# A change to a kernel

A Trainium2 kernel in raw Bass. Each change is traced through the code before it is run; then its result is given, and at the end why.

## The inputs

From the reference program:

~~~python
kernel_name = 'mk_decoder_postln_d1_seqx_r4_0e3bf9'
~~~

The reference program's inputs, by name, type and shape:

~~~text
x: float32 [8, 112, 512]
ctx_512: float32 [8, 375, 128]
L0_attn_wq_down: float32 [384, 512]
L0_attn_wq_up: float32 [2048, 384]
L0_attn_wq_rope: float32 [1024, 384]
L0_attn_q_norm_w: float32 [384]
L0_attn_wkv_down: float32 [128, 512]
L0_attn_kv_norm_w: float32 [128]
L0_attn_wkv_up: float32 [4096, 128]
L0_attn_wk_rope: float32 [64, 512]
L0_attn_wo: float32 [512, 2048]
L0_xattn_Wq: float32 [512, 512]
L0_xattn_Wkv_expand: float32 [1024, 128]
L0_xattn_Wout: float32 [512, 512]
L0_ffn_gate_w: float32 [512, 16]
L0_ffn_gate_b: float32 [16]
L0_ffn_ew1: float32 [16, 512, 128]
L0_ffn_eb1: float32 [16, 128]
L0_ffn_ew2: float32 [16, 128, 512]
L0_ffn_eb2: float32 [16, 512]
L0_ffn_sw1: float32 [2, 512, 2048]
L0_ffn_sb1: float32 [2, 2048]
L0_ffn_sw2: float32 [2, 2048, 512]
L0_ffn_sb2: float32 [2, 512]
~~~

## The kernel

This version passes the check below. Parts that the changes do not touch are left out, as marked.

~~~python
from collections import namedtuple
from contextlib import ExitStack
import concourse.bass as bass
from concourse import mybir
ALU = mybir.AluOpType
ACT = mybir.ActivationFunctionType
AX = mybir.AxisListType.X
F32 = mybir.dt.float32
F32R = mybir.dt.float32r
BF16 = mybir.dt.bfloat16
I32 = mybir.dt.int32
P = 128
B, S, D = 8, 112, 512
CTX = 375
T = B * S
TT = T // P
HALF = T // 2
HB = B // 2
KD = D // P
NH = 16
GH = 4
NG = NH // GH
QR, LAT, DN, DR = 384, 128, 128, 64
KQ = QR // P
DXH = D // NH
E = 16
# ... lines 27 to 35 left out
A_ROPE, A_UP, A_K = 0, KQ * 256, KQ * 256 + GH * QR
A_SIZE = A_K + GH * LAT
B_V, B_O = 0, GH * LAT
B_SIZE = B_O + GH * D
A_PIECES = [(0, A_UP), (A_UP, A_UP + 1024), (A_UP + 1024, A_SIZE)]
B_PIECES = [(B_V, B_O), (B_O, B_O + 2 * D), (B_O + 2 * D, B_SIZE)]
# ... lines 42 to 51 left out
    half = gap // 2
# ... lines 53 to 66 left out
NEXT, LAST = "+", "!"
def weave(steps, pattern, wrap=False, **fill):
    order = []
    for b in steps:
        for entry in pattern:
            if isinstance(entry, str):
# ... lines 73 to 75 left out
            elif wrap and b - entry[1] >= B:
                order.append((NEXT, entry[0], b - entry[1] - B))
    return order
def group_of(item):
# ... lines 80 to 87 stand in the diff
    2: [("G", 3), (NEXT, "SA", 0), ("G", 4)],
    3: [("G", 5), ("B", 3), (NEXT, "SA", 1), (NEXT, "SA", 2), (NEXT, "E", 0), (NEXT, "O", 0)],
    4: [("W", 0), (NEXT, "A", 0), ("G", 6), (NEXT, "R", 0)],
    5: [("W", 1), (NEXT, "E", 1), ("G", 7)],
    6: [(NEXT, "A", 1), ("W", 2), (NEXT, "A", 2), (NEXT, "O", 1)],
    7: [(NEXT, "Q", 0, 0), ("W", 3), (NEXT, "R", 1)],
    8: [(LAST, "CX"), (LAST, "L"), (NEXT, "Q", 1, 0), ("W", 4), (LAST, "LN1", 0), (NEXT, "Q", 2, 0),
        (NEXT, "Q", 3, 0), (NEXT, "Q", 0, 1)],
    9: [(LAST, "U1", 0), (LAST, "U1", 1), (LAST, "U1", 2), (NEXT, "G", 0), ("W", 5), (LAST, "U1", 3),
        (LAST, "U1", 4), (NEXT, "SB", 0), (NEXT, "Q", 1, 1), ("W", 6), (LAST, "LN1", 1)]}
# ... lines 98 to 104 stand in the diff
X_START = [("V", 0), ("K", 0), ("Q", 0), ("U1", 5), ("U1", 6)]
_first = {2: [("K", 1), ("Q", 1)], 3: [("V", 1)]}
_fill = {
    4: [(NEXT, "L")],
    5: [("X",)],
    6: [(NEXT, "K", 0), (NEXT, "Q", 0)],
    7: [(NEXT, "V", 0), ("W", 0), (LAST, "G", 0)],
    8: [("W", 1), ("W", 2), (LAST, "F", 0)],
    9: [("W", 3), ("W", 4), (LAST, "LN2", 0)],
    10: [(LAST, "U2", 0), (LAST, "U2", 1), (LAST, "U2", 2), (NEXT, "K", 1), (NEXT, "Q", 1)],
# ... lines 115 to 122 left out
class Jobs:
    def __init__(self, first, pre, body, kinds):
        self.pre = [i for i in pre if i[0] in kinds]
        self.body = [i for i in body if group_of(i)[1][0] in kinds]
        self.last = [i for i in self.body if i[0] != NEXT]
        own = self.pre + self.last
        self.per = {k: sum(i[0] == k for i in own) for k in kinds}
        self.rank = {i: sum(j[0] == i[0] for j in own[:n]) for n, i in enumerate(own)}
        self.first = first
        self.end = first + len(self.pre) + len(self.body) * (NG - 1) + len(self.last)
    def count(self, item, g):
        return self.per[item[0]] * g + self.rank[item] + 1
    def base(self, g):
# ... lines 136 to 142 stand in the diff
        else:
            dg, prev = group_of([i for m, i in enumerate(self.body) if m % 2 == n][-1])
            dg -= 1
        return Place(n % 2, number + n, prev, self.count(prev, g + dg))
Place = namedtuple("Place", "bank number prev prev_count")
AJ = Jobs(0, ATT_PRE, ATT_PE, "AEOQGBW")
XJ = Jobs(AJ.end, X_PRE_PE, X_PE, "QKVW")
def turns(fori, jobs, pre, body, step, between=None):
    def run(order, places, g, number):
        for i in order:
            dg, item = group_of(i[1:] if i[0] == LAST else i)
            step(item, g + dg, jobs.place(places, i, g, number) if i in places else None)
    run(pre, jobs.pre, 0, jobs.first)
    if between:
        between()
    with fori(0, NG - 1) as g:
        run([i for i in body if i[0] != LAST], jobs.body, g, jobs.base(g))
    run([i for i in body if i[0] != NEXT], jobs.last, NG - 1, jobs.base(NG - 1))
def last_batch(tile):
    return (P * tile + P - 1) // S
def build(nc, d, rows_in, rows_out, out):
    with ExitStack() as ctx:
        def sb(name, shape, dt=F32, at=ctx):
            return at.enter_context(nc.sbuf_tensor(name, shape, dt))
        def pair(name, shape, at=ctx):
            return sb(name + "_hi", shape, F32R, at), sb(name + "_lo", shape, F32R, at)
        def sem(name):
            return ctx.enter_context(nc.semaphore(name))
# ... lines 171 to 176 stand in the diff
        stage = sb("stage", [P, A_SIZE])
        ws_hi, ws_lo = pair("ws", [P, GH * D])
        both = ctx.enter_context(ExitStack())
        identb = sb("identb", [P, S], BF16, at=both)
# ... lines 181 to 183 left out
        negmax = sb("negmax", [P, 2, GH], at=both)
        rowsum = sb("rowsum", [P, 2, GH], at=both)
        rowinv = sb("rowinv", [P, 2, GH], at=both)
        att = ExitStack()
# ... lines 188 to 198 stand in the diff
        rinv = sb("rinv", [P, B, 2], at=first)
        krt = sb("krt", [P, 2, HALF], at=first)
        maskf = sb("maskf", [P, S], at=first)
        first.close()
        wa_hi, wa_lo = pair("wa", [P, A_SIZE], att)
# ... lines 204 to 207 left out
        qr = sb("qr", [P, GH, T], F32R, att)
        ZT_hi, ZT_lo = pair("ZT", [P, GH, T], att)
        qkT_hi, qkT_lo = pair("qkT", [P, KQ + 1, T], att)
        kvN_hi, kvN_lo = pair("kvN", [P, B, LAT], att)
        kr_hi, kr_lo = pair("kr", [P, T], att)
        tab = sb("tab", [P, 4, S], at=att)
        sT = sb("sT", [P, 2, GH * S], at=att)
# ... lines 215 to 267 left out
        xo_ld, x2_ld, wk_ld, c_ld, acc_ld, st_ld, cx_ld, b_ld, zero_st, sc_st, out_st = map(
            sem, "xo_ld x2_ld wk_ld c_ld acc_ld st_ld cx_ld b_ld zero_st sc_st out_st".split())
        x_ld = [sem(f"x_ld{k}") for k in range(KD)]
        w_ld = [sem(f"w_ld{k}") for k in range(KD)]
        pack_ld = [sem(f"pack_ld{half}") for half in range(2)]
        f_ld = [sem(f"f_ld{i}") for i in range(2)]
        xs_ld = [sem(f"xs_ld{i}") for i in range(2)]
        wg_ld = [sem(f"wg_ld{i}") for i in range(2)]
        yb_st = [sem(f"yb_st{i}") for i in range(2)]
        yg_ld = [sem(f"yg_ld{i}") for i in range(4)]
        (const_done, in_hi, in_lo, down_done, sq_done, eps_done, root_done, rinv_done, nat_done,
         kvn_hi, kvn_lo, tr_done, tr_hi, tr_lo, kr_done, kr_mul, kr_rot, krh, krl) = map(sem, (
            "const_done in_hi in_lo down_done sq_done eps_done root_done rinv_done nat_done kvn_hi "
            "kvn_lo tr_done tr_hi tr_lo kr_done kr_mul kr_rot krh krl").split())
        (a_hi, a_lo, bw_hi, bw_lo, xl_hi, xl_lo, xo_hi, xo_lo) = map(
            sem, "a_hi a_lo bw_hi bw_lo xl_hi xl_lo xo_hi xo_lo".split())
        a_job_hi = {k: sem(f"att_{k}_hi") for k in "AQB"}
        a_free = {k: sem(f"att_{k}_free") for k in "AEOQGBW"}
        x_job_hi = {k: sem(f"x_{k}_hi") for k in "QKV"}
        x_free = {k: sem(f"x_{k}_free") for k in "QKVW"}
        (job_done, sc_done, max_done, exp_done, inv_done, norm_done, pt_done,
         pt_hi, pt_free, z_done, z_hi, z_free, rot_add, rot_hi, rot_lo) = map(sem, (
            "job_done sc_done max_done exp_done inv_done norm_done pt_done pt_hi "
# ... lines 291 to 296 stand in the diff
        (g_hi, g_lo, g_log, g_lg, g_done, g_step, g_exp, g_mix, g_tr, e_one, e_hi, e_lo) = map(sem, (
            "g_hi g_lo g_log g_lg g_done g_step g_exp g_mix g_tr e_one e_hi e_lo").split())
        (zero_set, cum_done, rank_done, slot_done, xt_done, xg_hi, xg_lo, rw_hi, rw_lo, hu_done, hs_done,
         hb_done, hb_split, yb_done, yb_copied, added) = map(sem, (
             "zero_set cum_done rank_done slot_done xt_done xg_hi xg_lo rw_hi rw_lo hu_done hs_done "
             "hb_done hb_split yb_done yb_copied added").split())
        def f32(ap):
            return ap.bitcast(F32)
        PASSES = 3
        def part_b(j, v_dst, o_dst):
            lo, hi = B_PIECES[j]
# ... lines 308 to 313 stand in the diff
        def _(sp):
            for k in range(KD):
                sp.dma_start(wd[:, k, 0:D], d["wdown"][:, k, 0:D]).then_inc(w_ld[k], 16)
                sp.dma_start(xT[:, k, 0:HALF], d["xT"][:, k, 0:HALF]).then_inc(x_ld[k], 16)
            sp.dma_start(xT[:, :, HALF:T], d["xT"][:, :, HALF:T]).then_inc(x2_ld, 16)
            sp.dma_start(wd[:, :, D:768], d["wdown"][:, :, D:768]).then_inc(wk_ld, 16)
            for dst, name in ((ident, "ident"), (maskf, "mask"), (wnorm, "wnorm")):
                sp.dma_start(dst[:, :], d[name]).then_inc(c_ld, 16)
            sp.dma_start(tab[:, :, :], d["tab"]).then_inc(c_ld, 16)
            sp.dma_start(stage[:, 0:A_SIZE], d["wa"][0, :, :]).then_inc(st_ld, 16)
            sp.dma_start(acc[:, :, :], d["xN"]).then_inc(acc_ld, 16)
            def pack(g, half):
                sp.wait_ge(rot_lo, 2 * g + half + 2)
                for part, src in enumerate((ro_hi, ro_lo)):
                    for o in range(2):
                        for h in range(GH):
                            row = 64 * part + 32 * o
                            sp.dma_start(
                                f32(qr[row:row + 32, h, half * HALF:(half + 1) * HALF]),
                                f32(src[32 * h:32 * h + 32, o, :])).then_inc(pack_ld[half], 16)
            def load_b(g):
                sp.wait_ge(a_lo, g * len(A_PIECES) + len(A_PIECES))
                sp.dma_start(stage[:, 0:B_SIZE], d["wb"][g, :, :]).then_inc(st_ld, 16)
            load_b(0)
            pack(0, 0)
            pack(0, 1)
            with sp.Fori(1, NG) as g:
                sp.wait_ge(bw_lo, g * len(B_PIECES))
                sp.dma_start(stage[:, 0:A_SIZE], d["wa"][g, :, :]).then_inc(st_ld, 16)
                load_b(g)
                pack(g, 0)
                pack(g, 1)
            sp.wait_ge(bw_lo, NG * len(B_PIECES))
            sp.dma_start(stage[:, 0:X_O], d["wx"][0, :, 0:X_O]).then_inc(st_ld, 16)
            sp.dma_start(stage[:, X_O:X_SIZE], d["wx"][0, :, X_O:X_SIZE]).then_inc(xo_ld, 16)
            sp.wait_ge(sc_done, B * NG)
            sp.dma_start(cx[:, :, :], d["ctxT"][:, :, 0:S]).then_inc(cx_ld, 16)
            with sp.Fori(1, NG) as g:
                sp.wait_ge(xl_lo, g)
                sp.dma_start(stage[:, 0:X_O], d["wx"][g, :, 0:X_O]).then_inc(st_ld, 16)
                sp.wait_ge(xo_lo, g)
                sp.dma_start(stage[:, X_O:X_SIZE], d["wx"][g, :, X_O:X_SIZE]).then_inc(xo_ld, 16)
                sp.wait_ge(zero_set, 1)
                for i in range(NZERO):
                    sp.dma_start(rows_in[i, g - 1, :, :], zero[:, :]).then_inc(zero_st, 16)
            sp.wait_ge(xo_lo, NG)
            with sp.Fori(0, 2 * NF) as i:
                for s in range(2):
                    sp.wait_ge(fw_lo, 2 * i + s + 1)
                    sp.dma_start(stage[:, s * ROW:(s + 1) * ROW], d["wf"][2 * i + s, :, :])\
                      .then_inc(f_ld[s], 16)
            for t in range(TT):
                sp.wait_ge(ln_out, 2 * TT + t + 1)
                sp.dma_start(out[:, t, :], acc2[:, t, :]).then_inc(out_st, 16)
            sp.wait_ge(out_st, 16 * TT)
        @block.gpsimd
        def _(pool):
            def normalise(base, g, b, per):
# ... lines 372 to 374 left out
                nc.gpsimd.tensor_tensor(p, p, rowinv[0:S, b % 2, :].unsqueeze(2).broadcast_to([S, GH, S]),
                                        ALU.mult).then_inc(norm_done, 1)
            def low_l(g):
                pool.wait_ge(xl_hi, g + 1)
# ... lines 379 to 388 stand in the diff
                    for k in "EO":
                        pool.wait_ge(a_free[k], AJ.count((k, j), g))
# ... lines 391 to 396 stand in the diff
                    if not isinstance(g, int):
                        pool.wait_ge(sc_done, B * g - B + HB * (j + 1))
                    nc.gpsimd.tensor_tensor(ro_lo[:, :, :], rt[:, :, :], f32(ro_hi[:, :, :]),
                                            ALU.subtract).then_inc(rot_lo, 1)
                elif kind == "N":
                    normalise(0, g, j, B)
                elif kind == "CX":
                    pool.wait_ge(cxs_hi, 1)
                    nc.gpsimd.tensor_tensor(cx_lo[:, :, :], cx[:, :, :], f32(cx_hi[:, :, :]), ALU.subtract)\
# ... lines 406 to 413 left out
            pool.wait_ge(a_free["W"], 1 + NG * TT)
# ... lines 415 to 422 left out
            def x_step(item, g, at):
                if item[0] == "N":
                    normalise(NG * B, g, item[1], B)
                elif item[0] == "X":
                    pool.wait_ge(xo_hi, g + 1)
                    nc.gpsimd.tensor_tensor(wx_lo[:, X_O:X_SIZE], stage[:, X_O:X_SIZE],
                                            f32(wx_hi[:, X_O:X_SIZE]), ALU.subtract).then_inc(xo_lo, 1)
# ... lines 430 to 473 left out
        def _(act):
            def copy(dst, src, **kw):
                return nc.scalar.activation(dst, src, ACT.Copy, **kw)
            for s_, n in ((exp_done, 2), (gelu_done, 3), (pack_ld[0], 16), (pack_ld[1], 16)):
                act.sem_inc(s_, n)
            for k in range(KD):
                act.wait_ge(w_ld[k], 16)
                copy(wd_hi[:, k, 0:D], wd[:, k, 0:D]).then_inc(in_hi, 1)
                act.wait_ge(x_ld[k], 16)
                copy(xT_hi[:, k, 0:HALF], xT[:, k, 0:HALF]).then_inc(in_hi, 1)
            act.wait_ge(x2_ld, 16)
            copy(xT_hi[:, :, HALF:T], xT[:, :, HALF:T]).then_inc(in_hi, 1)
            act.wait_ge(wk_ld, 16)
            copy(wd_hi[:, :, D:768], wd[:, :, D:768]).then_inc(in_hi, 1)
# ... lines 488 to 494 stand in the diff
                                         scale=float(QR) ** -0.5, accum_out=ss[0:S, b, 0:1])
                    nc.scalar.activation(junk[0:S, b, QR:QR + LAT], ps[0:S, b, QR:QR + LAT], ACT.Square,
                                         scale=float(LAT) ** -0.5, accum_out=ss[0:S, b, 1:2])\
                        .then_inc(sq_done, 1)
# ... lines 499 to 518 stand in the diff
                nc.scalar.activation(rstd[:, lo:hi], rstd[:, lo:hi], ACT.Sqrt).then_inc(ln_root, 1)
            def turned(i, t, dst):
                act.wait_ge(lt_done, TT * i + t + 1)
                copy(dst[:, :, t * P:(t + 1) * P],
                     ps[:, TURN_BANK[i][t], :].rearrange("p (c s) -> p c s", c=KD)).then_inc(lt_hi, 1)
            def split_l(g):
                act.wait_ge(st_ld, 32 * NG + 16 * g + 16)
                copy(wx_hi[:, 0:X_O], stage[:, 0:X_O]).then_inc(xl_hi, 1)
# ... lines 527 to 534 left out
            def transposed(m, b):
                act.wait_ge(pt_done, m + 1)
                copy(PT_hi[0:S, b % 2, :], ps[0:S, 2 + b % 2, 0:GH * S]).then_inc(pt_hi, 1)
            def att_step(item, g, at):
                kind, j = item[0], item[-1] if len(item) < 3 else item[1]
                if kind in ("A", "Q", "B"):
                    act.wait_ge(job_done, at.number + 1)
                    bank = ps[:, 6 + at.bank, :]
                    if kind == "A":
                        ins = copy(wa_hi[:, A_UP + j * D:A_UP + (j + 1) * D], bank, scale=ATT_SCALE)
                    elif kind == "B":
                        ins = copy(ws_hi[:, j * D:(j + 1) * D], bank)
# ... lines 547 to 552 stand in the diff
                elif kind == "R":
                    act.wait_ge(rot_add, 2 * g + j + 1)
                    act.wait_ge(pack_ld[1 - j], 16 + 256 * (g + j))
                    copy(ro_hi[:, :, :], rt[:, :, :]).then_inc(rot_hi, 1)
                elif kind == "SA":
                    lo, hi = A_PIECES[j]
                    act.wait_ge(st_ld, 32 * g + 16)
                    copy(wa_hi[:, lo:hi], stage[:, lo:hi]).then_inc(a_hi, 1)
                elif kind == "SB":
                    if j == 0:
                        act.wait_ge(st_ld, 32 * g + 32)
                        act.wait_ge(a_free["A"], AJ.count(("A", KQ - 1), g))
                    elif j == 1:
                        act.wait_ge(job_done, AJ.base(g))
                    copy(part_b(j, wa_hi, ws_hi), stage[:, slice(*B_PIECES[j])]).then_inc(bw_hi, 1)
# ... lines 568 to 571 left out
                elif kind == "Z":
                    act.wait_ge(z_done, B * g + j + 1)
                    copy(ZT_hi[:, :, j * S:(j + 1) * S],
                         ps[:, 4 + j % 2, 0:GH * S].rearrange("p (h s) -> p h s", h=GH))\
                        .then_inc(z_hi, 1)
                elif kind == "CX":
                    act.wait_ge(cx_ld, 16)
                    copy(cx_hi[:, :, :], cx[:, :, :]).then_inc(cxs_hi, 1)
                elif kind == "L":
                    split_l(0)
                elif kind == "LN1":
# ... lines 583 to 589 stand in the diff
                if kind == "L":
                    split_l(g)
                elif kind == "X":
                    act.wait_ge(xo_ld, 16 * g + 16)
                    act.wait_ge(x_free["W"], 1 + TT * g)
                    copy(wx_hi[:, X_O:X_SIZE], stage[:, X_O:X_SIZE]).then_inc(xo_hi, 1)
                elif kind in ("Q", "K", "V"):
                    act.wait_ge(job_done, at.number + 1)
                    bank = ps[:, 6 + at.bank, :]
                    if kind == "Q":
                        ins = copy(qx_hi[:, j * HALF:(j + 1) * HALF], bank[:, 0:HALF], scale=X_SCALE)
                    elif kind == "V":
                        ins = copy(vN_hi[0:S, HB * j:HB * j + HB, :],
                                   bank[0:S, :].rearrange("p (b v) -> p b v", b=HB))
# ... lines 604 to 630 left out
                elif kind == "G":
                    act.wait_ge(b_ld, 80)
                    copy(gw_hl[:, :, 0:E], gw[:, :, :]).then_inc(g_hi, 1)
                    copy(e2s[:, :], e2[:, :]).then_inc(e_hi, 1)
                    copy(trib[:, :], rt_c[:, R_TRI:R_TRI + P]).then_inc(g_hi, 1)
# ... lines 636 to 649 left out
            def block_step(kind, i):
                r = i % 2
                if kind == "T":
# ... lines 653 to 655 left out
                    copy(xg[:, r, :, 0, :], ps[:, 5, :].rearrange("p (k s) -> p k s", k=KD)).then_inc(xg_hi, 1)
                elif kind == "W":
# ... lines 658 to 660 left out
                    copy(wg_hi[:, r, :], wg[:, r, 0:CHUNK]).then_inc(rw_hi, 1)
# ... lines 662 to 668 left out
                elif kind == "Y":
# ... lines 670 to 672 left out
                    copy(yb[:, r, :], ps[:, 7, :]).then_inc(yb_copied, 1)
            w1_hi = ws_hi[:, :].rearrange("p (j n) -> p j n", j=FG)
            for n in range(NF):
                for k, unit in enumerate(UNITS):
# ... lines 677 to 689 left out
                    elif (n, k) == (1, 9):
                        act.wait_ge(g_tr, 1)
                        copy(cTs[:, 0:4 * P], ps[0:3 * BIAS, 6, :]).then_inc(e_hi, 1)
                        copy(cTs[:, 4 * P:T], ps[0:3 * BIAS, 7, 0:T - 4 * P]).then_inc(e_hi, 1)
# ... lines 694 to 699 left out
        def _(dve):
            def low(dst, src, hi, **kw):
                return nc.vector.tensor_tensor(dst, src, f32(hi), ALU.subtract)
            def low_scaled(dst, src, hi, scale):
                return nc.vector.scalar_tensor_tensor(dst, src, scale, f32(hi), ALU.mult, ALU.subtract)
            for s_, n in ((pt_free, 2), (z_free, 2), (fw_lo, 2), (h_lo_done, 4),
                          (y_free, 2), (a_free["W"], 1), (x_free["W"], 1)):
                dve.sem_inc(s_, n)
            for k in range(KD):
                dve.wait_ge(in_hi, 2 * k + 1)
                low(wd_lo[:, k, 0:D], wd[:, k, 0:D], wd_hi[:, k, 0:D]).then_inc(in_lo, 1)
                dve.wait_ge(in_hi, 2 * k + 2)
                low(xT_lo[:, k, 0:HALF], xT[:, k, 0:HALF], xT_hi[:, k, 0:HALF]).then_inc(in_lo, 1)
            dve.wait_ge(in_hi, 2 * KD + 1)
            low(xT_lo[:, :, HALF:T], xT[:, :, HALF:T], xT_hi[:, :, HALF:T]).then_inc(in_lo, 1)
# ... lines 715 to 727 stand in the diff
                        dve.wait_ge(tr_done, b - 3)
                        dve.wait_ge(kvn_hi, b - 3)
                    for q, (lo, hi) in enumerate(((0, QR), (QR, QR + LAT))):
                        ins = nc.vector.scalar_tensor_tensor(nat[0:S, b % 4, lo:hi], ps[0:S, b, lo:hi],
# ... lines 732 to 765 stand in the diff
                                        ps[0:S, b % 2, 0:GH * S].rearrange("p (h k) -> p h k", h=GH),
                                        AX, ALU.max, negate=True).then_inc(max_done, 1)
            def row_inverse(m, b):
                dve.wait_ge(exp_done, m + 3)
                nc.vector.reciprocal(rowinv[0:S, b % 2, :], rowsum[0:S, b % 2, :]).then_inc(inv_done, 1)
            def transposed(m, b):
                dve.wait_ge(pt_hi, m + 1)
                low(PT_lo[0:S, b % 2, :], ps[0:S, 2 + b % 2, 0:GH * S], PT_hi[0:S, b % 2, :])\
# ... lines 774 to 779 stand in the diff
                dve.wait_ge(free["W"], 1 + TT * (NG - 1) + t + 1)
                nc.vector.bn_stats(stats[:, t, :], acc[:, t, :]).then_inc(ln_stat, 1)
            def layernorm(i, r):
                lo, hi = LN_PARTS[r]
                dve.wait_ge(ln_stat, TT * i + hi)
                for t in range(lo, hi):
# ... lines 786 to 788 left out
                nc.vector.tensor_scalar(rstd[:, lo:hi], mv[:, lo:hi, 1], LN_EPS, None, ALU.add)\
                  .then_inc(ln_eps, 1)
                dve.wait_ge(ln_root, 2 * i + r + 1)
                nc.vector.reciprocal(rstd[:, lo:hi], rstd[:, lo:hi]).then_inc(ln_inv, 1)
                dve.wait_ge(ln_inv, 2 * i + r + 1)
                for t in range(lo, hi):
                    nc.vector.tensor_scalar(acc[:, t, :], acc[:, t, :], mv[:, t, 0:1], rstd[:, t:t + 1],
                                            ALU.subtract, ALU.mult).then_inc(ln_out, 1)
            def turned(i, t, dst, hi):
                dve.wait_ge(lt_hi, TT * i + t + 1)
                cols = slice(t * P, (t + 1) * P)
                low(dst[:, :, cols], ps[:, TURN_BANK[i][t], :].rearrange("p (c s) -> p c s", c=KD),
                    hi[:, :, cols]).then_inc(lt_lo, 1)
            def att_step(item, g, at):
                kind, j = item[0], item[-1] if len(item) < 3 else item[1]
                m = B * g + j if kind in ("S", "N", "T", "Z") else None
                if kind in ("A", "Q", "B"):
                    dve.wait_ge(a_job_hi[kind], AJ.count(item, g))
                    bank = ps[:, 6 + at.bank, :]
# ... lines 808 to 810 left out
                    elif kind == "B":
                        cols = slice(j * D, (j + 1) * D)
                        ins = low(ws_lo[:, cols], bank, ws_hi[:, cols])
                    else:
                        cols = slice(item[2] * HALF, (item[2] + 1) * HALF)
                        ins = low(qa_lo[:, j, cols], bank[:, 0:HALF], qa_hi[:, j, cols])
                    ins.then_inc(a_free[kind], 1)
                elif kind in "EO":
                    dst = rt if kind == "E" else ru
                    tabs = (0, 1) if kind == "E" else (1, 0)
                    dve.wait_ge(job_done, at.number + 1)
                    if kind == "E":
                        dve.wait_ge(rot_lo, 2 * g + j + 1)
                    for i in range(2):
                        ins = nc.vector.tensor_tensor(batches(dst[:, i, :]),
# ... lines 826 to 831 stand in the diff
                    low(wa_lo[:, lo:hi], stage[:, lo:hi], wa_hi[:, lo:hi]).then_inc(a_lo, 1)
                elif kind == "SB":
                    dve.wait_ge(bw_hi, len(B_PIECES) * g + j + 1)
                    low(part_b(j, wa_lo, ws_lo), stage[:, slice(*B_PIECES[j])],
                        part_b(j, wa_hi, ws_hi)).then_inc(bw_lo, 1)
# ... lines 837 to 842 left out
                elif kind == "Z":
                    dve.wait_ge(z_hi, m + 1)
                    cols = slice(j * S, (j + 1) * S)
                    low(ZT_lo[:, :, cols], ps[:, 4 + j % 2, 0:GH * S].rearrange("p (h s) -> p h s", h=GH),
                        ZT_hi[:, :, cols]).then_inc(z_free, 1)
                elif kind == "W":
                    add_output(at, j, a_free["W"])
                    if isinstance(g, int):
                        tile_stats(0, j, a_free)
                elif kind == "LN1":
# ... lines 853 to 859 stand in the diff
                if kind in ("Q", "K", "V"):
                    dve.wait_ge(x_job_hi[kind], XJ.count(item, g))
                    bank = ps[:, 6 + at.bank, :]
                    bs = slice(HB * j, HB * j + HB)
                    if kind == "Q":
                        cols = slice(j * HALF, (j + 1) * HALF)
                        ins = low_scaled(qx_lo[:, cols], bank[:, 0:HALF], qx_hi[:, cols], X_SCALE)
                    elif kind == "V":
                        ins = low(vN_lo[0:S, bs, :], bank[0:S, :].rearrange("p (b v) -> p b v", b=HB),
                                  vN_hi[0:S, bs, :])
                    else:
                        for h in range(GH):
                            r = slice(DXH * h, DXH * (h + 1))
                            ins = low(kb_lo[r, bs, h, :],
                                      bank[r, 0:HALF].rearrange("p (b s) -> p b s", b=HB),
# ... lines 875 to 899 left out
                elif kind == "F":
# ... lines 901 to 903 left out
                    low(ws_lo[:, cols], stage[:, j * ROW:j * ROW + CHUNK], ws_hi[:, cols]).then_inc(fw_lo, 1)
                elif kind == "G":
                    dve.wait_ge(g_hi, 1)
                    low(gw_hl[:, :, E:2 * E], gw[:, :, :], gw_hl[:, :, 0:E]).then_inc(g_lo, 1)
                    dve.wait_ge(e_hi, 1)
                    low(e2s[BIAS:2 * BIAS, :], e2[BIAS:2 * BIAS, :], e2s[BIAS:2 * BIAS, :]).then_inc(e_lo, 1)
# ... lines 910 to 943 left out
            def mixture():
# ... lines 945 to 947 left out
                V.tensor_tensor(mix3[:, :, :, 0:E], both_[:, :, :].unsqueeze(2).broadcast_to(thrice),
                                soft[:, :, :].unsqueeze(2).broadcast_to(thrice), ALU.mult).then_inc(g_mix, 1)
# ... lines 950 to 982 left out
            def up_half(n, j, half):
# ... lines 984 to 986 left out
                low(h_lo[:, j, cols], hf[:, q % 4, :], h_hi[:, j, cols]).then_inc(h_lo_done, 1)
# ... lines 988 to 994 left out
            def split_chunk(c, dst, hi):
                dve.wait_ge(fw_hi, c + 1)
                low(dst.rearrange("p j n -> p (j n)"), stage[:, (c % 2) * ROW:(c % 2) * ROW + CHUNK],
                    hi.rearrange("p j n -> p (j n)")).then_inc(fw_lo, 1)
            def block_step(kind, i):
# ... lines 1000 to 1004 left out
                elif kind == "W":
                    dve.wait_ge(rw_hi, i + 1)
                    V.tensor_copy(b1g[:, r:r + 1], wg[:, r, CHUNK:CHUNK + 1])
                    low(wg_lo[:, r, :], wg[:, r, 0:CHUNK], wg_hi[:, r, :]).then_inc(rw_lo, 1)
                elif kind == "H":
# ... lines 1010 to 1014 left out
                    low(hb_lo[:, r, :], hb[:, r, :], hb_hi[:, r, :]).then_inc(hb_split, 1)
            def final_tile(t):
# ... lines 1017 to 1021 left out
                V.tensor_scalar(rstd[:, t:t + 1], mv[:, t, 1:2], LN_EPS, None, ALU.add).then_inc(ln_eps, 1)
# ... lines 1023 to 1025 left out
                V.tensor_scalar(acc2[:, t, :], acc2[:, t, :], mv[:, t, 0:1], rstd[:, t:t + 1],
                                ALU.subtract, ALU.mult).then_inc(ln_out, 1)
            w1_hi, w1_lo = (x[:, :].rearrange("p (j n) -> p j n", j=FG) for x in (ws_hi, ws_lo))
            for n in range(NF):
                for k, unit in enumerate(UNITS):
# ... lines 1031 to 1078 left out
                    for c, t in combined(n, k):
# ... lines 1080 to 1084 left out
                        V.scalar_tensor_tensor(acc2[:, t, :], yg[:, m % 4, :], pk[:, c, t:t + 1], acc2[:, t, :],
                                               ALU.mult, ALU.add).then_inc(added, 1)
        @block.tensor
        def _(pe):
# ... lines 1089 to 1097 left out
            for r in range(2):
                for k in range(KD):
                    pe.wait_ge(in_lo, 2 * k + 2 if r == 0 else 2 * KD + 1)
                    for b in range(HB * r, HB * r + HB):
                        ops = three(two((xT_hi, xT_lo), slice(None), k, slice(b * S, (b + 1) * S)),
                                    two((wd_hi, wd_lo), slice(None), k, slice(0, D)))
                        for i, (w, x) in enumerate(ops):
# ... lines 1105 to 1107 left out
                            ins.then_inc(down_done, 1)
            def turn_latents(b):
                pe.wait_ge(nat_done, b + 1)
                for c in range(4):
# ... lines 1112 to 1133 stand in the diff
                mm(heads(dst), w[0:S, :], x[0:S, :].unsqueeze(1).broadcast_to([S, GH, S]), start=True,
                   stop=False, skip_group_check=True)
            def transposes(m, b):
                pe.wait_ge(norm_done, m + 1)
# ... lines 1138 to 1150 left out
            def turn(i, t):
                pe.wait_ge(ln_out, TT * i + t + 1)
                bank = TURN_BANK[i][t]
                if bank in TURN_BANK[i][:t]:
                    pe.wait_ge(lt_lo, TT * i + TURN_BANK[i].index(bank) + 1)
                for c in range(KD):
                    ins = nc.tensor.transpose(ps[:, bank, c * P:(c + 1) * P], acc[:, t, c * P:(c + 1) * P],
                                              ident[:, :])
                ins.then_inc(lt_done, 1)
            def keys_ready():
                pe.wait_ge(kvn_lo, B)
                pe.wait_ge(krl, 2)
                pe.wait_ge(const_done, 1)
            def att_step(item, g, at):
                kind, j = item[0], item[-1] if len(item) < 3 else item[1]
# ... lines 1166 to 1171 stand in the diff
                    cols = slice(j * HALF, (j + 1) * HALF)
                    ins = product(bank[:, 0:HALF],
                                  [(two(wa, slice(None), slice(off + 256 * c, off + 256 * c + P)),
                                    two((qkT_hi, qkT_lo), slice(None), c, cols)) for c in range(KQ)])
                elif kind == "A":
                    pe.wait_ge(a_lo, len(A_PIECES) * (g + 1))
                    for h in range(GH):
                        u, k = A_UP + j * D + h * P, A_K + h * LAT
                        ins = product(bank[:, h * LAT:(h + 1) * LAT],
                                      [(two(wa, slice(None), slice(u, u + P)),
                                        two(wa, slice(None), slice(k, k + LAT)))])
                elif kind == "Q":
                    pe.wait_ge(a_free["A"], AJ.count(("A", KQ - 1), g))
                    cols = slice(item[2] * HALF, (item[2] + 1) * HALF)
# ... lines 1186 to 1194 left out
                elif kind == "W":
                    pe.wait_ge(z_free, 2 + B * g + last_batch(j) + 1)
                    pe.wait_ge(a_free["B"], AJ.count(("B", GH - 1), g))
# ... lines 1198 to 1200 left out
                elif kind == "G":
                    if isinstance(g, int) and g == 0 and j == 0:
                        keys_ready()
                    pe.wait_ge(a_free["Q"], AJ.count(("Q", GH - 1, j // HB), g))
                    pe.wait_ge(pack_ld[j // HB], 16 + 256 * (g + 1))
# ... lines 1206 to 1215 left out
                if kind == "S":
                    pe.wait_ge(exp_done, B * g + j + 1)
                    pe.wait_ge(a_free["G"], AJ.count(("G", j), g))
# ... lines 1219 to 1228 left out
            def att_ready():
                for item in AJ.pre[-2:]:
                    pe.wait_ge(a_free[item[0]], AJ.count(item, 0))
            turns(pe.Fori, AJ, ATT_PRE, ATT_PE, att_step, att_ready)
            pe.wait_ge(a_free["W"], 1 + NG * TT)
            def x_step(item, g, at):
                kind, j = item[0], item[-1]
                m = NG * B + B * g
                if at:
                    bank_free(x_free, at)
                    bank = ps[:, 6 + at.bank, :]
# ... lines 1240 to 1264 left out
                if kind == "S":
# ... lines 1266 to 1268 left out
                    pe.wait_ge(x_free["K"], XJ.count(("K", j // HB), g))
                    pe.wait_ge(x_free["Q"], XJ.count(("Q", j // HB), g))
# ... lines 1271 to 1279 left out
                elif kind == "Z":
                    pe.wait_ge(x_free["V"], XJ.count(("V", j // HB), g))
# ... lines 1282 to 1286 left out
            def x_ready():
                for item in XJ.pre[-2:]:
                    pe.wait_ge(x_free[item[0]], XJ.count(item, 0))
# ... lines 1290 to 1469 left out
~~~

## The check

Each version is built for the chip and then run in the instruction-level simulator with its race detector on. The run must end, and the outputs must be finite and agree with the reference within bounds. A version can fail by a data race, a semaphore race, a deadlock, NaN or inf, wrong values, a read of memory that it has not written, or a refusal by the build. The simulator fills memory that was never written with NaN and refuses most reads of bytes that still belong to an earlier tile.

## Change 1, to the kernel above

~~~diff
--- before.py
+++ after.py
@@ -80,8 +80,16 @@
     return (1, item[1:]) if item[0] == NEXT else (0, item)
 LN_PARTS = [(0, TT - 2), (TT - 2, TT)]
 TURN_BANK = [(0, 1, 2, 3, 0, 1, 2), (0, 1, 2, 3, 4, 3, 7)]
-ATT_PRE = [("E", 0), ("O", 0), ("A", 0), ("R", 0), ("E", 1), ("A", 1), ("A", 2), ("O", 1), ("Q", 0, 0),
-           ("R", 1), ("Q", 1, 0), ("Q", 2, 0), ("Q", 3, 0), ("Q", 0, 1), ("G", 0), ("SB", 0), ("Q", 1, 1)]
+_lat0, _lat1 = [("LAT", b) for b in range(HB)], [("LAT", b) for b in range(HB, B)]
+_kvn = [("VAL", b) for b in range(HB, B)]
+_q = [("Q", 1, 0), ("Q", 2, 0), ("Q", 3, 0), ("Q", 0, 1), ("G", 0), ("SB", 0), ("Q", 1, 1)]
+ATT_PRE = _lat0 + [("A", 0), ("A", 1), ("E", 0), ("O", 0), ("KR", 0)] + _lat1 + [
+    ("KR", 1), ("A", 2), ("E", 1), ("O", 1), ("Q", 0, 0)] + _q
+ATT_PRE_ACT = _lat0 + [("RMS", 1), ("A", 0), ("A", 1)] + _kvn + [("R", 0)] + _lat1 + [
+    ("A", 2), ("Q", 0, 0), ("R", 1)] + _q
+ATT_PRE_DVE = _lat0 + [("RMS", 1), ("A", 0), ("A", 1), ("E", 0), ("O", 0), ("NAT", 1), ("KR", 0)] + _lat1 + [
+    ("KR", 1)] + _kvn + [("A", 2), ("E", 1), ("O", 1), ("Q", 0, 0)] + _q
+PRE_BANK = {("A", 0): 0, ("A", 1): 1, ("E", 0): 2, ("O", 0): 3}
 _fill = {
     0: [("SB", 1), ("G", 1), ("Q", 2, 1), ("SB", 2), ("G", 2), ("B", 0), ("B", 1)],
     1: [("B", 2), ("Q", 3, 1)],
@@ -98,7 +106,7 @@
 ATT_PE = weave(range(10), [("Z", 2), ("S", 0), ("T", 1), "fill"], fill=_fill)
 ATT_ACT = weave(range(10), [("Z", 2), ("T", 1), ("S", 0), "fill"], fill=_fill)
 ATT_DVE = weave(range(10), [("S", 0), ("T", 1), ("Z", 2), ("N", 0), "fill"], fill=_fill)
-ATT_POOL_PRE = [("O", 0), ("R", 0), ("O", 1), ("R", 1)]
+ATT_POOL_PRE = [("O", 0), ("R", 0), ("KR", 0), ("KR", 1), ("O", 1), ("R", 1)]
 ATT_POOL = weave(range(10), [("N", 0), "fill"],
                  fill={3: [(NEXT, "O", 0)], 4: [(NEXT, "R", 0)], 6: [(NEXT, "O", 1)], 7: [(NEXT, "R", 1)],
                        8: [(LAST, "CX"), (LAST, "L"), (LAST, "KB")]})
@@ -136,7 +144,9 @@
         return self.first + len(self.pre) + len(self.body) * g
     def place(self, places, item, g, number):
         n = places.index(item)
-        if n >= 2:
+        if places is self.pre and item in PRE_BANK:
+            return Place(PRE_BANK[item] - 6, number + n, None, None)
+        if n >= 2 and places[n - 2] not in PRE_BANK:
             dg, prev = group_of(places[n - 2])
         elif places is self.pre:
             return Place(n % 2, number + n, None, None)
@@ -171,6 +181,7 @@
         ps = ctx.enter_context(nc.psum_tensor("ps", [P, 8, 512], F32))
         acc = sb("acc", [P, TT, D])
         ident = sb("ident", [P, P])
+        one = sb("one", [P, 1])
         stats = sb("stats", [P, TT, 6])
         mv = sb("mv", [P, TT, 2])
         rstd = sb("rstd", [P, TT])
@@ -188,11 +199,12 @@
         first = ExitStack()
         xT = sb("xT", [P, KD, T], at=first)
         wd = sb("wd", [P, KD, 768], at=first)
+        junk = sb("junk", [P, B, D], BF16, at=first)
+        sb("over_ro", [P, 9216 - 8704], at=first)
         xT_hi, xT_lo = pair("xT", [P, KD, T], first)
         wd_hi, wd_lo = pair("wd", [P, KD, 768], first)
         wnorm = sb("wnorm", [P, D], at=first)
         nat = sb("nat", [P, 4, D], at=first)
-        junk = sb("junk", [P, B, D], BF16, at=first)
         ss = sb("ss", [P, B, 2], at=first)
         ss_eps = sb("ss_eps", [P, B, 2], at=first)
         ss_root = sb("ss_root", [P, B, 2], at=first)
@@ -291,6 +303,7 @@
             "pt_free z_done z_hi z_free rot_add rot_hi rot_lo").split())
         (ln_stat, ln_mv, ln_eps, ln_root, ln_inv, ln_out, lt_done, lt_hi, lt_lo) = map(sem, (
             "ln_stat ln_mv ln_eps ln_root ln_inv ln_out lt_done lt_hi lt_lo").split())
+        one_set = sem("one_set")
         kb_zero, cxs_hi, cxs_lo = map(sem, "kb_zero cxs_hi cxs_lo".split())
         (fw_hi, fw_lo, up_done, gelu_done, h_lo_done, y_done, y_free) = map(sem, (
             "fw_hi fw_lo up_done gelu_done h_lo_done y_done y_free").split())
@@ -308,6 +321,7 @@
             return v_dst[:, A_K:A_SIZE] if j == 0 else o_dst[:, lo - B_O:hi - B_O]
         def three(w, x):
             return ((w[0], x[0]), (w[0], x[1]), (w[1], x[0]))
+        rope_keys = (krt, sT)
         ws, wa, wx = (ws_hi, ws_lo), (wa_hi, wa_lo), (wx_hi, wx_lo)
         block = ctx.enter_context(nc.Block())
         @block.sync
@@ -379,10 +393,8 @@
                 nc.gpsimd.tensor_tensor(wx_lo[:, 0:X_O], stage[:, 0:X_O], f32(wx_hi[:, 0:X_O]),
                                         ALU.subtract).then_inc(xl_lo, 1)
             pool.sem_inc(rot_lo, 1)
-            for i, (lo, hi) in enumerate(A_PIECES):
-                pool.wait_ge(a_hi, i + 1)
-                nc.gpsimd.tensor_tensor(wa_lo[:, lo:hi], stage[:, lo:hi], f32(wa_hi[:, lo:hi]),
-                                        ALU.subtract).then_inc(a_lo, 1)
+            nc.gpsimd.memset(one[:, :], 1.0).then_inc(one_set, 1)
+            pool.wait_ge(one_set, 1)
             def att_step(item, g, at):
                 kind, j = item[0], item[-1]
                 if kind == "O":
@@ -391,6 +403,17 @@
                     nc.gpsimd.tensor_tensor(rt[:, 0, :], rt[:, 0, :], ru[:, 0, :], ALU.subtract)
                     nc.gpsimd.tensor_tensor(rt[:, 1, :], rt[:, 1, :], ru[:, 1, :], ALU.add)\
                       .then_inc(rot_add, 1)
+                elif kind == "KR":
+                    cols = slice(j * HALF, (j + 1) * HALF)
+                    rot = rope_keys[j]
+                    pool.wait_ge(kr_mul, j + 1)
+                    nc.gpsimd.tensor_tensor(rot[:, 0, :], rot[:, 0, :], rot[:, 1, :], ALU.add).then_inc(kr_rot, 1)
+                    pool.wait_ge(kr_rot, j + 1)
+                    nc.gpsimd.tensor_tensor(kr_hi[:, cols], rot[:, 0, :], one[:, :].broadcast_to([P, HALF]),
+                                            ALU.mult).then_inc(krh, 1)
+                    pool.wait_ge(krh, j + 1)
+                    nc.gpsimd.tensor_tensor(kr_lo[:, cols], rot[:, 0, :], f32(kr_hi[:, cols]), ALU.subtract)\
+                      .then_inc(krl, 1)
                 elif kind == "R":
                     pool.wait_ge(rot_hi, 2 * g + j + 1)
                     pool.wait_ge(pack_ld[1 - j], 16 + 256 * (g + j))
@@ -488,7 +511,7 @@
             act.wait_ge(c_ld, 64)
             copy(identb[0:S, :], ident[0:S, 0:S])
             copy(maskb[0:S, :], maskf[0:S, :]).then_inc(const_done, 1)
-            for r in range(2):
+            def squares(r):
                 for b in range(HB * r, HB * r + HB):
                     act.wait_ge(down_done, b + 1)
                     nc.scalar.activation(junk[0:S, b, 0:QR], ps[0:S, b, 0:QR], ACT.Square,
@@ -499,20 +522,16 @@
                 act.wait_ge(eps_done, r + 1)
                 nc.scalar.activation(ss_root[0:S, HB * r:HB * r + HB, :],
                                      ss_eps[0:S, HB * r:HB * r + HB, :], ACT.Sqrt).then_inc(root_done, 1)
-                if r == 1:
-                    act.wait_ge(in_lo, 2 * KD + 2)
-                    act.wait_ge(st_ld, 16)
-                    for lo, hi in A_PIECES:
-                        copy(wa_hi[:, lo:hi], stage[:, lo:hi]).then_inc(a_hi, 1)
-                for b in range(HB * r, HB * r + HB):
-                    act.wait_ge(nat_done, b + 1)
-                    copy(kvN_hi[0:S, b, :], nat[0:S, b % 4, QR:QR + LAT]).then_inc(kvn_hi, 1)
-                    act.wait_ge(tr_done, b + 1)
-                    copy(qkT_hi[:, :, b * S:(b + 1) * S],
-                         ps[:, b, 0:4 * S].rearrange("p (c s) -> p c s", c=4)).then_inc(tr_hi, 1)
-            for half in range(2):
-                act.wait_ge(kr_rot, half + 1)
-                copy(kr_hi[:, half * HALF:(half + 1) * HALF], krt[:, 0, :]).then_inc(krh, 1)
+            def values(b):
+                act.wait_ge(nat_done, b + 1)
+                copy(kvN_hi[0:S, b, :], nat[0:S, b % 4, QR:QR + LAT]).then_inc(kvn_hi, 1)
+            squares(0)
+            act.wait_ge(in_lo, 2 * KD + 2)
+            act.wait_ge(st_ld, 16)
+            for lo, hi in A_PIECES:
+                copy(wa_hi[:, lo:hi], stage[:, lo:hi]).then_inc(a_hi, 1)
+            for b in range(HB):
+                values(b)
             def layernorm_root(i, r):
                 lo, hi = LN_PARTS[r]
                 act.wait_ge(ln_eps, 2 * i + r + 1)
@@ -547,6 +566,14 @@
                     else:
                         ins = copy(qa_hi[:, j, item[2] * HALF:(item[2] + 1) * HALF], bank[:, 0:HALF])
                     ins.then_inc(a_job_hi[kind], 1)
+                elif kind == "LAT":
+                    act.wait_ge(tr_done, j + 1)
+                    copy(qkT_hi[:, :, j * S:(j + 1) * S],
+                         ps[:, j, 0:4 * S].rearrange("p (c s) -> p c s", c=4)).then_inc(tr_hi, 1)
+                elif kind == "RMS":
+                    squares(j)
+                elif kind == "VAL":
+                    values(j)
                 elif kind == "G":
                     act.wait_ge(job_done, at.number + 1)
                     copy(sT[0:S, j % 2, :], ps[0:S, 6 + at.bank, 0:GH * S]).then_inc(a_free["G"], 1)
@@ -583,7 +610,7 @@
                     layernorm_root(0, j)
                 elif kind == "U1":
                     turned(0, j, x1T_hi)
-            turns(act.Fori, AJ, ATT_PRE, ATT_ACT, att_step)
+            turns(act.Fori, AJ, ATT_PRE_ACT, ATT_ACT, att_step)
             def x_step(item, g, at):
                 kind, j = item[0], item[-1]
                 m = NG * B + B * g
@@ -715,13 +742,14 @@
             dve.wait_ge(in_hi, 2 * KD + 2)
             low(wd_lo[:, :, D:768], wd[:, :, D:768], wd_hi[:, :, D:768]).then_inc(in_lo, 1)
             dve.wait_ge(c_ld, 64)
-            for r in range(2):
+            def rms(r):
                 rows = slice(HB * r, HB * r + HB)
                 dve.wait_ge(sq_done, HB * r + HB)
                 nc.vector.tensor_scalar(ss_eps[0:S, rows, :], ss[0:S, rows, :], RMS_EPS, None, ALU.add)\
                   .then_inc(eps_done, 1)
                 dve.wait_ge(root_done, r + 1)
                 nc.vector.reciprocal(rinv[0:S, rows, :], ss_root[0:S, rows, :]).then_inc(rinv_done, 1)
+            def latents(r):
                 dve.wait_ge(rinv_done, r + 1)
                 for b in range(HB * r, HB * r + HB):
                     if b >= 4:
@@ -732,34 +760,20 @@
                                                              rinv[0:S, b, q:q + 1], wnorm[0:S, lo:hi],
                                                              ALU.mult, ALU.mult)
                     ins.then_inc(nat_done, 1)
-                for b in range(HB * r, HB * r + HB):
-                    dve.wait_ge(kvn_hi, b + 1)
-                    low(kvN_lo[0:S, b, :], nat[0:S, b % 4, QR:QR + LAT], kvN_hi[0:S, b, :])\
-                        .then_inc(kvn_lo, 1)
-                    dve.wait_ge(tr_hi, b + 1)
-                    cols = slice(b * S, (b + 1) * S)
-                    low(qkT_lo[:, :, cols], ps[:, b, 0:4 * S].rearrange("p (c s) -> p c s", c=4),
-                        qkT_hi[:, :, cols]).then_inc(tr_lo, 1)
+            def values(b):
+                dve.wait_ge(kvn_hi, b + 1)
+                low(kvN_lo[0:S, b, :], nat[0:S, b % 4, QR:QR + LAT], kvN_hi[0:S, b, :]).then_inc(kvn_lo, 1)
+            rms(0)
+            latents(0)
+            for i, (lo, hi) in enumerate(A_PIECES):
+                dve.wait_ge(a_hi, i + 1)
+                low(wa_lo[:, lo:hi], stage[:, lo:hi], wa_hi[:, lo:hi]).then_inc(a_lo, 1)
+            for b in range(HB):
+                values(b)
             def table(i):
                 return tab[:, i, :].unsqueeze(1).broadcast_to([P, HB, S])
             def batches(ap):
                 return ap.rearrange("p (b s) -> p b s", b=HB)
-            for half in range(2):
-                if half:
-                    dve.wait_ge(krl, half)
-                for s in range(2):
-                    dve.wait_ge(kr_done, 2 * half + s + 1)
-                    ins = nc.vector.tensor_tensor(batches(krt[:, s, :]),
-                                                  batches(ps[:, 2 * half + s, 0:HALF]), table(2 + s),
-                                                  ALU.mult)
-                ins.then_inc(kr_mul, 1)
-                dve.wait_ge(kr_mul, half + 1)
-                nc.vector.tensor_tensor(krt[:, 0, :], krt[:, 0, :], krt[:, 1, :], ALU.add)\
-                  .then_inc(kr_rot, 1)
-                dve.wait_ge(krh, half + 1)
-                cols = slice(half * HALF, (half + 1) * HALF)
-                low(kr_lo[:, cols], krt[:, 0, :], kr_hi[:, cols]).then_inc(krl, 1)
-            dve.wait_ge(acc_ld, 16)
             def row_max(m, b):
                 dve.wait_ge(sc_done, m + 1)
                 nc.vector.tensor_reduce(negmax[0:S, b % 2, :],
@@ -774,6 +788,7 @@
                     .then_inc(pt_free, 1)
             def add_output(at, t, free):
                 dve.wait_ge(job_done, at.number + 1)
+                dve.wait_ge(acc_ld, 16)
                 nc.vector.tensor_tensor(acc[:, t, :], ps[:, 6 + at.bank, :], acc[:, t, :], ALU.add)\
                   .then_inc(free, 1)
             def tile_stats(i, t, free):
@@ -826,6 +841,23 @@
                                                       batches(ps[:, 6 + at.bank, 0:HALF]),
                                                       table(tabs[i]), ALU.mult)
                     ins.then_inc(a_free[kind], 1)
+                elif kind == "LAT":
+                    dve.wait_ge(tr_hi, j + 1)
+                    cols = slice(j * S, (j + 1) * S)
+                    low(qkT_lo[:, :, cols], ps[:, j, 0:4 * S].rearrange("p (c s) -> p c s", c=4),
+                        qkT_hi[:, :, cols]).then_inc(tr_lo, 1)
+                elif kind == "RMS":
+                    rms(j)
+                elif kind == "NAT":
+                    latents(j)
+                elif kind == "VAL":
+                    values(j)
+                elif kind == "KR":
+                    for s in range(2):
+                        dve.wait_ge(kr_done, 2 * j + s + 1)
+                        ins = nc.vector.tensor_tensor(batches(rope_keys[j][:, s, :]),
+                                                      batches(ps[:, 2 * j + s, 0:HALF]), table(2 + s), ALU.mult)
+                    ins.then_inc(kr_mul, 1)
                 elif kind == "SA":
                     lo, hi = A_PIECES[j]
                     dve.wait_ge(a_hi, len(A_PIECES) * g + j + 1)
@@ -853,7 +885,7 @@
                     layernorm(0, j)
                 elif kind == "U1":
                     turned(0, j, x1T_lo, x1T_hi)
-            turns(dve.Fori, AJ, ATT_PRE, ATT_DVE, att_step)
+            turns(dve.Fori, AJ, ATT_PRE_DVE, ATT_DVE, att_step)
             def x_step(item, g, at):
                 kind, j = item[0], item[-1]
                 m = NG * B + B * g
@@ -1112,22 +1144,17 @@
                     ins = nc.tensor.transpose(ps[:, b, c * S:(c + 1) * S], nat[0:S, b % 4, c * P:(c + 1) * P],
                                               ident[0:S, 0:S])
                 ins.then_inc(tr_done, 1)
-            for b in range(HB):
-                turn_latents(b)
-            pe.wait_ge(in_lo, 2 * KD + 2)
-            for half in range(2):
+            def rope_key(half):
+                pe.wait_ge(in_lo, 2 * KD + 2)
                 for s in range(2):
                     bank = 2 * half + s
-                    pe.wait_ge(tr_lo, bank + 1)
+                    item = ("A", s) if half == 0 else ("EO"[s], 0)
+                    pe.wait_ge(a_free[item[0]], AJ.count(item, 0))
                     cols = slice(half * HALF, (half + 1) * HALF)
                     product(ps[:, bank, 0:HALF],
                             [(two((wd_hi, wd_lo), slice(None), k, slice(D + P * s, D + P * s + P)),
                               two((xT_hi, xT_lo), slice(None), k, cols)) for k in range(KD)])\
                         .then_inc(kr_done, 1)
-                if half == 0:
-                    for b in range(HB, B):
-                        turn_latents(b)
-            pe.wait_ge(tr_lo, B)
             def heads(ap):
                 return ap.rearrange("p (h s) -> p h s", h=GH)
             def mask(dst, w, x):
@@ -1166,6 +1193,14 @@
                 if at:
                     bank_free(a_free, at)
                     bank = ps[:, 6 + at.bank, :]
+                if kind == "LAT":
+                    turn_latents(j)
+                    return
+                if kind == "KR":
+                    rope_key(j)
+                    return
+                if isinstance(g, int) and g == 0:
+                    pe.wait_ge(tr_lo, HB if item in PRE_BANK else B)
                 if kind in "EO":
                     pe.wait_ge(a_lo, len(A_PIECES) * g + 1)
                     off = A_ROPE + (0 if kind == "E" else P)
~~~

### Trace

1. Hunks in order.
 - Order lists: `ATT_PRE` (PE), new `ATT_PRE_ACT`, `ATT_PRE_DVE`, and `PRE_BANK` sending A0, A1, E0, O0 to PSUM banks 0 to 3.
 - `ATT_POOL_PRE` gains KR0 and KR1 after R0.
 - `place` returns `PRE_BANK[item] - 6` and no predecessor.
 - `one` [P,1] is new; `junk` moves between `wd` and `xT_hi`, followed by the filler `over_ro`.
 - `one_set` semaphore; `rope_keys = (krt, sT)`.
 - Pool: the `wa_lo` split leaves, `one` memset arrives, KR does add, round, low (`kr_rot`, `krh`, `krl`).
 - ACT: squares, values and LAT become items. DVE: rms, latents, values, LAT, KR become items and `a_lo` moves here; the `acc_ld` wait moves into `add_output`.
 - PE: `rope_key` runs inside the list; `tr_lo` waits are added.

2. Job numbers. `AJ.pre` keeps A0, A1, E0, O0, A2, E1, O1, Q00, Q10, Q20, Q30, Q01, G0, Q11: numbers 0 to 13, 14 as before. "LAT", "KR", "SB" are not substrings of "AEOQGBW". A2 (n=4) finds `places[2]` in `PRE_BANK` and gets bank 6 with no predecessor; E1 gets bank 7; O1 waits on A2; Q00 on E1. The last two are still G0 and Q11, so the first body trip matches. Per-kind ranks keep the order A0, A1, A2. Closed.

3. PSUM banks. Does A0 overwrite bank 0 too soon? `pe.wait_ge(tr_lo, HB if item in PRE_BANK else B)` demands 4, so DVE has finished reading banks 0 to 3. KR0 rewrites banks 0 and 1 after `a_free["A"]` reaches 1 and 2; KR1 rewrites 2 and 3 after `a_free["E"]` and `a_free["O"]` reach 1. A2 at bank 6 waits for `tr_lo` 8, after the last LAT reads of banks 4 to 7. S0 rewrites bank 0 only after G0, whose `keys_ready` wants `krl` 2, which follows `kr_mul` 2. Closed by those waits.

4. Deadlock. DVE E0 needs `rot_lo` 1 (Pool's `sem_inc`) and `job_done` 3. NAT1 needs `tr_done` and `kvn_hi` up to 4, both met by the first half. ACT's VAL 4 to 7 need `nat_done` 8, which DVE gives after O0. ACT R0 needs `rot_add` 1, from Pool O0 after E0 and O0 are freed. DVE LAT4 needs ACT LAT4, behind R0, which by then can run. E1 needs `rot_lo` 2 from Pool R0, before Pool's KR0. ACT R1 needs `pack_ld[0]` at 16+256, which pack(0,0) supplies with 16 DMAs of 16. No cycle appears.

5. Pool operands. `one` is written by the memset and awaited through `one_set`. KR works on SBUF only (`krt`, `sT`, `kr_hi`, `kr_lo`, `one`), so GpSimd touches no PSUM; the add waits on DVE's `kr_mul`, and each later step on the preceding Pool semaphore. `sT` is next written by ACT G0, after `krl` 2. The `a_lo` increments number three for group 0, now from DVE, so `load_b(0)` still sees 3. Closed.

6. Overlay. `first.close()` lets the att tensors take the same bytes as `first`. In 4-byte words from the common base, `first` is now: `xT` 0..3584, `wd` 3584..6656, `junk` 6656..8704 (8192 bytes), `over_ro` 8704..9216, `xT_hi` 9216..12800, `xT_lo` 12800..16384, `wd_hi` 16384..19456, `wd_lo` 19456..22528, then `wnorm`, `nat`, the small tensors, `krt` 25152..26048, `maskf` to 26160.

7. att begins with `wa_hi` and `wa_lo`, A_SIZE = 2816 words each, to 5632. The four lines before `qr` are left out. The constants 9216 and 8704 in `over_ro` reveal the intended fit: `rt`, `ru`, `ro_hi`, `ro_lo`, 896 words each, carry 5632 to exactly 9216. The remaining pair known from use, `qa_hi[:, j, ...]` with four j and T columns, takes 2 x 3584 words, to 16384. `qr` (printed next) would then be 16384..19968, lying on `wd_hi`. This placement is an inference, but its sizes agree with the change's own constants.

8. Are the early users of that region safe? `wa_hi` is written after `in_lo` 2*KD+2, when the plain `xT` and `wd` have been read. `rt` lies on `wd`, the same. `ru` lies on `junk`: DVE's O0 comes after RMS1, which waits for `sq_done` 8. `ro_hi` lies on `junk`: ACT's R0 comes after `squares(1)` and its wait on `eps_done`. `qa` lies on `xT_hi` and `xT_lo`, read by KR0 and KR1: ACT's Q00 waits for `job_done` 8, and PE runs Q00 after KR1; the Trainium skill's TensorE page states that matmuls start and complete in program order. These close. `ZT` covers `nat` and `krt` and is written only after `keys_ready`, so it closes too.

9. `qr` remains. The writer is SP: `sp.wait_ge(rot_lo, 2 * g + half + 2)`, so pack(0,0) waits for `rot_lo` 2: the initial 1 plus Pool R0. The last readers of `wd_hi` are the KR matmuls, columns `D + P * s` onward. Does `rot_lo` 2 imply that KR1 has finished?

10. Backward chain. Pool R0 needs ACT R0, which needs `rot_add` 1 (Pool O0, from DVE E0 and O0, from PE `job_done` 4) and, by ACT order, VAL 4 to 7 (`nat_done` 8 from DVE NAT1). NAT1 waits for `tr_done` at most 4. The latest PE event in the chain is O0. On PE, KR0, LAT 4 to 7 and KR1 all follow O0. DVE KR0 stands after NAT1, and Pool's KR0 after R0. SP's other waits before it are `load_b(0)`'s `a_lo` 3 and nothing more. No semaphore orders KR0 or KR1 before pack(0,0). In the earlier version every `rope_key` ran on PE before E0, so `rot_lo` 2 implied they were done; that order is what moved.

11. Do the bytes meet? pack(0,0) writes `qr` [*, h, 0:448]. For h=3: 16384 + 2688 = 19072 to 19520. KR reads `wd_hi` for k=3, columns 512..768: 16384 + 2304 + 512 = 19200 to 19456. It lies wholly inside. For h=2: 18176..18624 against k=2's 18432..18688; for h=1: 17280..17728 against 17664..17920. The 16 DMAs cover all 128 partitions, and the matmuls read all 128.

12. Timing cannot excuse it: after `nat_done` 8, PE still has to do the last transposes and KR1's 24 products over 448 columns. Meanwhile ACT VAL7, ACT R0 and Pool R0 lead to the DMA. Nothing closes the overlap. If the write lands first, the rope key also becomes wrong, but the unordered access is met before the values are compared.

13. Remaining places. `acc_ld` now precedes each `add_output`, and the first reader of `acc` printed is there. DVE's `values` 0 to 3 precede RMS1's increment of `eps_done` to 2, ACT waits for that before raising `root_done` to 2, and DVE waits for `root_done` 2 before NAT1, so the reuse of `nat[b % 4]` is ordered on DVE; PE's and ACT's reads are covered by `tr_done` and `kvn_hi`. No other fault.

14. Weighing. Banks, job numbers and waits hold. The one fault found is the unordered pack(0,0) DMA into `qr` against the rope-key matmuls reading `wd_hi`. It rests on the inferred position of `qr`, which the 9216 constant supports strongly. The forecast is a data race.

Verdict before the run: it fails with a data race (chance of passing: 12 in 100).

### Result

The version failed with a data race.

~~~text
RaceCondition: Single-core race (core 0)
WRITE(qr) without proper synchronization with prior op READ(wd_hi) which is PE instruction #199, but this WRITE is only synchronized with PE instructions through #154. The current op is SDMA packets on HWDGE queue of SP (qSPDynamicHW) engines 0,1,2,3,4,5,6,7,8,9,10,11,12,13,14,15 (#18 on engine 0).
Prior Instruction I-4331 :  PE Matmult out=[dt.float32@ps_set+1024:[[4096, 128], [1, 448]]] in=[dt.float32r@xT_lo_set+1344:[[3584, 128], [1, 448]], dt.float32r@wd_hi_set+1280:[[3072, 128], [1, 128]]] start_tensor_calc=False stop_tensor_calc=False tile_size=(128, 128) tile_position=(0, 0) 
Current Instruction I-72 :  SP DMACopy out=[dt.float32@qr_set+896:[[3584, 32], [1, 448]]] in=[dt.float32@ro_hi_set+28672:[[896, 32], [1, 448]]] queue=qSPDynamicHW mode=Copy oob_is_err=True cce_op=AluOpType.bypass single_packet=False ant_dge_precooked=False  update:S[pack_ld0]+=16
~~~

## Trying a fix

Steps 9 to 11 found this. `qr_set+896` is head 1 of `pack(0, 0)`; PE #199 reads `wd_hi_set+1280` into `ps_set+1024`, the second rope key, beyond PE #154. SP needs the fourth `kr_done` before its first pack; waiting there keeps the new order.

~~~diff
--- before.py
+++ after.py
@@ -350,4 +350,5 @@
                 sp.dma_start(stage[:, 0:B_SIZE], d["wb"][g, :, :]).then_inc(st_ld, 16)
             load_b(0)
+            sp.wait_ge(kr_done, 4)
             pack(0, 0)
             pack(0, 1)
~~~

Each `rope_key` call raises `kr_done` twice, so 4 follows every read of `wd_hi` and `wd_lo` and covers both packs. No cycle appears: neither PE KR1 nor what it awaits needs `pack_ld`; ACT R1 and Pool R1, which do, come later. No space or increment is added. The remaining risk is a second overlay or ordering fault behind this one, in left-out lines, which weighs moderately. Chance of passing: 85 in 100.

The patched version passed the check.

The pass confirms that the added wait on `kr_done` orders the first packs behind the rope-key reads and brings no deadlock in the simulator; the patched version was not run on a chip. It cures the fault. It gives up the overlap of `pack(0, 0)` with the second rope key, while the reordered lists of the other engines stay. The packs in the loop need no further wait, since SP issues them after it has passed this one.

## Why change 1 failed

The rule is that, where two tensors share bytes, every read and write of those bytes through the earlier tensor has to be ordered before any engine or DMA writes them through the later one. `first.close()` creates that sharing. Before the change, PE ran both rope-key halves ahead of E0, so the rotation chain behind `rot_lo` implied that they were finished.

A chip would be harmed too, likely (not run): the Trainium skill's architecture page calls unsynchronised access to the same memory a real hazard.

The trace in hindsight. Steps 9 to 11 decided it and hold. Step 7 had to infer the layout of left-out lines from tensor sizes; the message names the same tensor pair, and its offsets fit that layout. One small falsehood: step 8, "`ru` lies on `junk`". By that layout `ru` covers 6528 to 7424, so its first 128 words lie on `wd`, which ends at 6656; the wait that covers plain `wd` closes them. The pass of the patched version settles the remaining doubts on deadlock and the other overlays for the simulator. The trace named no second fault, and none showed.

To carry over. When work is moved later in one engine's order, check every tensor it reads or writes that shares bytes with a later tensor: for each later writer of those bytes, follow its waits back to the moved accesses, DMA writers included.
